# A change to a kernel

A Trainium2 kernel in raw Bass. Each change is traced through the code before it is run; then its result is given, and at the end why.

## The inputs

From the reference program:

~~~python
kernel_name = 'mk_metaformer_d4_conv_nhwc256_r4_ac9c43'
~~~

The reference program's inputs, by name, type and shape:

~~~text
x: float32 [8, 32, 32, 64]
L0_ffn_Wr: float32 [64, 8]
L0_ffn_br: float32 [8]
L0_ffn_ln_g: float32 [8, 64]
L0_ffn_ln_b: float32 [8, 64]
L0_ffn_W1: float32 [8, 64, 256]
L0_ffn_b1: float32 [8, 256]
L0_ffn_W2: float32 [8, 256, 64]
L0_ffn_b2: float32 [8, 64]
L1_conv_w1: float32 [1, 1, 64, 16]
L1_conv_b1: float32 [1, 1, 1, 16]
L1_conv_w2: float32 [3, 3, 64, 16]
L1_conv_b2: float32 [1, 1, 1, 16]
L1_conv_w3: float32 [1, 1, 64, 1]
L1_conv_b3: float32 [1, 1, 1, 1]
L1_ffn_Wr: float32 [64, 8]
L1_ffn_br: float32 [8]
L1_ffn_ln_g: float32 [8, 64]
L1_ffn_ln_b: float32 [8, 64]
L1_ffn_W1: float32 [8, 64, 256]
L1_ffn_b1: float32 [8, 256]
L1_ffn_W2: float32 [8, 256, 64]
L1_ffn_b2: float32 [8, 64]
L2_conv_z1: float32 [64, 16]
L2_conv_z2: float32 [144, 16]
L2_conv_z3: float32 [16, 64]
L2_conv_bn1_bias: float32 [16]
L2_conv_bn1_weight: float32 []
L2_conv_bn2_bias: float32 [16]
L2_conv_bn2_weight: float32 []
L2_conv_bn3_bias: float32 [64]
L2_conv_bn3_weight: float32 []
L2_ffn_router_w: float32 [8, 64]
L2_ffn_w1: float32 [8, 682, 64]
L2_ffn_w2: float32 [8, 64, 682]
L2_ffn_w3: float32 [8, 682, 64]
L3_conv_weights: float32 [32, 32, 32, 32, 2]
L3_conv_pct: float32 [32, 33, 32]
L3_conv_w: float32 [32]
L3_ffn_router_w: float32 [8, 64]
L3_ffn_w1: float32 [8, 682, 64]
L3_ffn_w2: float32 [8, 64, 682]
L3_ffn_w3: float32 [8, 682, 64]
~~~

## The kernel

This version passes the check below. Parts that the changes do not touch are left out, as marked.

~~~python
import math
from contextlib import ExitStack
import numpy as np
import concourse.bass as bass
from concourse import mybir
F32 = mybir.dt.float32
F32R = mybir.dt.float32r
I32 = mybir.dt.int32
ALU = mybir.AluOpType
ACT = mybir.ActivationFunctionType
AX = mybir.AxisListType
P = 128
BATCH, SIDE, CH = 8, 32, 64
# ... lines 14 to 23 left out
class Chain:
    def __init__(self, eng, sem):
        self.eng, self.sem, self.n, self.at = eng, sem, 0, {}
# ... lines 27 to 31 left out
    def link(self, ins, name=None):
        self.mark(ins, name)
        self.eng.wait_ge(self.sem, self.n)
# ... lines 35 to 132 left out
def turn_tensor(nc, pe, k, s, keep, columns):
    def turn(g, slot, first):
# ... lines 135 to 140 left out
        for t in range(GROUP):
            last = nc.tensor.transpose(k.turn_ps[slot][:, t * P:(t + 1) * P],
                                       k.parts[:, slot, t, :, :].rearrange("p a c -> p (a c)"), k.ident[:, :])
# ... lines 144 to 270 left out
    t0, t1 = q * QUARTER_TILES, (q + 1) * QUARTER_TILES
# ... lines 272 to 288 left out
    t0, t1 = q * QUARTER_TILES, (q + 1) * QUARTER_TILES
# ... lines 290 to 305 left out
def keep_running(nc, k, bank, n):
    for _ in range(n):
        nc.tensor.matmul(bank, k.ident[:, :], k.X[:, 0:8, :].rearrange("p t c -> p (t c)"), start=True, stop=True)
def moe_stage(nc, sem, k, name):
# ... lines 310 to 313 left out
    UNITS = 4
# ... lines 315 to 319 left out
    with ExitStack() as ctx:
# ... lines 321 to 341 left out
        up_ps = [ps(f"up_ps{i}") for i in range(UNITS)]
# ... lines 343 to 425 left out
            def add(g):
                dve.wait_ge(turned_back, g + 1)
                x = k.X[:, g * 2 * GROUP:(g + 1) * 2 * GROUP, :]
                nc.vector.tensor_tensor(x, out_ps[:, :].rearrange("p (t c) -> p t c", c=CH), x, ALU.add)\
                    .then_inc(x_added, 1)
# ... lines 431 to 485 left out
        def _(pe):
            def turn(g):
# ... lines 488 to 491 left out
                for i in range(GROUP):
                    tile = 2 * (g * GROUP + i)
                    last = nc.tensor.transpose(up_ps[g % UNITS][:, i * P:(i + 1) * P],
                                               k.D[:, tile:tile + 2, :].rearrange("p t c -> p (t c)"), k.ident[:, :])
# ... lines 496 to 503 left out
            def up_step(g, n):
# ... lines 505 to 508 left out
                for j in range(UNITS):
# ... lines 510 to 512 left out
                    for half, out in halves_of:
                        last = nc.tensor.matmul(up_ps[j][out, :],
# ... lines 515 to 517 left out
            def turn_gates(quarters):
# ... lines 519 to 524 left out
                for q in quarters:
                    last = nc.tensor.transpose(out_ps[:, q * P:(q + 1) * P], ordered[:, q * P:(q + 1) * P],
                                               k.ident[:, :])
# ... lines 528 to 542 left out
            def turn_back(g):
# ... lines 544 to 548 left out
                for i in range(GROUP):
                    last = nc.tensor.transpose(out_ps[:, i * P:(i + 1) * P], total[:, i * P:(i + 1) * P],
                                               k.ident[:, :])
                last.then_inc(turned_back, 1)
            keep_running(nc, k, y_ps[BANKS - 1][:, :], 10)
# ... lines 554 to 563 left out
            keep_running(nc, k, y_ps[BANKS - 1][:, :], 2)
# ... lines 565 to 589 left out
        def _(act):
# ... lines 591 to 607 left out
            for g in range(SUPERS):
                act.wait_ge(turned, g + 1)
                nc.scalar.copy(T[:, g * NTOK:(g + 1) * NTOK], up_ps[g % UNITS][:, :]).then_inc(kept, 1)
            exponents(0)
            act.wait_ge(vec, k.at["b1"])
            for g in range(SUPERS):
                for n in range(steps):
# ... lines 615 to 618 left out
                    for j in range(UNITS):
                        bias_at = p * SQUARES_OF + 2 * c + j // 2
                        act.wait_ge(up_done, UNITS * at + j + 1)
                        nc.scalar.activation(hidden[:, n % 2 * UNITS + j, :], up_ps[j][:, :], ACT.Gelu,
# ... lines 623 to 633 left out
HELD = 26
WEIGHTS = 4
# ... lines 636 to 642 left out
ALL_SLOTS = 2 * TOKENS // BLOCK + SPARES
# ... lines 644 to 649 left out
SLOT_BLOCKS = ALL_SLOTS
# ... lines 651 to 656 left out
WEIGHT_COLS = UP_COLS + (BESIDE + 1) * CH
# ... lines 658 to 680 left out
class RouteMemory:
    def __init__(self, sb):
        self.L, self.marked, self.soft, self.G, self.F, self.S, self.place = (
            sb(n, [P, TILES, E]) for n in ("L", "marked", "soft", "G", "F", "S", "place"))
# ... lines 685 to 687 left out
        self.goes_on = [sb(f"goes_on{h}", [P, E * (t1 - t0)]) for h, (t0, t1) in enumerate(RANGES)]
def sparse_stage(nc, sem, k, name):
    dram = k.dram
    blocks_of_rows = k.slots.rearrange("(b p j) c -> b p j c", p=P, j=SUB)
    with ExitStack() as ctx:
# ... lines 693 to 697 left out
        block_expert, block_place = sb("block_expert", [P, SLOT_BLOCKS], I32), sb("block_place", [P, SLOT_BLOCKS], I32)
        weights = sb("weights", [P, WEIGHTS, WEIGHT_COLS])
# ... lines 700 to 755 left out
        def load_weights(sp, expert, b):
            sp.dma_start(weights[:, b % WEIGHTS, :],
# ... lines 758 to 762 left out
        with ExitStack() as inner:
# ... lines 764 to 784 left out
            def _(dve):
# ... lines 786 to 840 left out
                def place(h):
# ... lines 842 to 855 left out
                    for c, one in enumerate((r.G, r.F)):
# ... lines 857 to 876 left out
                for h, (t0, t1) in enumerate(RANGES):
# ... lines 878 to 905 left out
            def _(sp):
# ... lines 907 to 913 left out
                for b, expert in enumerate(registers(block_expert, 0, WEIGHTS)):
                    load_weights(sp, expert, b)
            @block.tensor
            def _(pe):
                def turn(g):
                    for i, (t0, t1) in enumerate(PARTS):
# ... lines 920 to 923 left out
                    for i in range(GROUP):
                        tile = 2 * (g * GROUP + i)
                        last = nc.tensor.transpose(turn_ps[g % 2][:, i * P:(i + 1) * P],
                                                   k.D[:, tile:tile + 2, :].rearrange("p t c -> p (t c)"),
                                                   k.ident[:, :])
# ... lines 929 to 956 left out
            def _(act):
                def square(i):
                    t0, t1 = PARTS[i]
                    act.wait_ge(vec, k.at[f"centred{i}"])
                    nc.scalar.activation(sq[:, t0:t1, :], k.D[:, t0:t1, :], ACT.Square).then_inc(squared, 1)
                def take_root(i):
                    t0, t1 = PARTS[i]
                    act.wait_ge(vec, k.at[f"var{i}"])
                    nc.scalar.activation(root[:, t0:t1], var[:, t0:t1], ACT.Sqrt, bias=k.eps_t[:, :], scale=1.0 / CH)\
                        .then_inc(rooted, 1)
                def keep(i):
                    t0, t1 = PARTS[i]
                    for g in range(t0 // (2 * GROUP), t1 // (2 * GROUP)):
                        act.wait_ge(turned, g + 1)
                        if g >= 2:
                            act.wait_ge(multiplied, g - 1)
                        nc.scalar.copy(ring[:, g % 2, :], turn_ps[g % 2][:, :]).then_inc(kept, 1)
                def lay_rows(i):
                    t0, t1 = PARTS[i]
                    act.wait_ge(vec, k.at[f"normed{i}"])
                    for c in (0, 1):
                        nc.scalar.copy(rows[c][:, t0:t1, 0:CH], k.D[:, t0:t1, :]).then_inc(rows_set, 1)
                def exponents(h):
                    t0, t1 = RANGES[h]
                    act.wait_ge(vec, k.at[f"shifted{h}"])
                    nc.scalar.activation(r.soft[:, t0:t1, :], r.soft[:, t0:t1, :], ACT.Exp).then_inc(exped, 1)
                    act.wait_ge(vec, k.at[f"second{h}"])
                    nc.scalar.activation(r.g2[:, t0:t1], r.g2[:, t0:t1], ACT.Exp).then_inc(exped, 1)
                square(0)
                square(1)
                take_root(0)
                take_root(1)
                keep(0)
                keep(1)
                lay_rows(0)
                lay_rows(1)
                exponents(0)
                square(2)
                take_root(2)
                square(3)
                keep(2)
                take_root(3)
                keep(3)
                lay_rows(2)
                lay_rows(3)
                exponents(1)
            @block.gpsimd
            def _(pool):
                pool.wait_ge(rows_set, 4)
                for c in (0, 1):
                    pool.wait_ge(vec, k.at[f"slots0{c}"])
                    for tile in range(*RANGES[0]):
                        store_row(0, c, tile)
                pool.wait_ge(rows_set, 8)
        with ExitStack() as inner:
            def sbi(n, shape, dt=F32):
                return inner.enter_context(nc.sbuf_tensor(f"{name}_{n}", shape, dt))
            def psi(n):
                return inner.enter_context(nc.psum_tensor(f"{name}_{n}", [P, 512], F32))
            UPS = len(PARTS_OF_HIDDEN)
            up_ps = [[psi(f"up_ps{w}{i}") for i in (0, 1)] for w in (0, 1)]
            y_ps = [psi(f"y_ps{i}") for i in (0, 1)]
            turn_ps = inner.enter_context(nc.psum_tensor(f"{name}_turned_ps", [P, 2, 512], F32))
            xin = sbi("xin", [P, HELD, SUB, ROW])
            turned = sbi("turned", [P, 2, BLOCK])
            silu = sbi("silu", [P, 2, 2 * BLOCK])
            hidden = sbi("hidden", [P, 2, HIDDEN_COLS])
            y_half = sbi("y_half", [P, 2, P])
            yout = sbi("yout", [P, HELD, SUB, CH])
            x_loaded = [sem(f"{name}_x_loaded{i}") for i in range(HELD)]
            y_stored = [sem(f"{name}_y_stored{i}") for i in range(HELD)]
            x_turned, x_copied, up_done, silu_done, hidden_done = (
                sem(f"{name}_{n}") for n in ("x_turned2", "x_copied", "up_done", "silu_done", "hidden_done"))
            down_done, y_first, y_kept, turned_back, y_ready = (
                sem(f"{name}_{n}") for n in ("down_done", "y_first", "y_kept", "turned_back", "y_ready"))
            halves_of = [slice(h * CH, (h + 1) * CH) for h in (0, 1)]
            OUT = slice(P, P + CH)
            back = [source.rearrange("(p t) c -> p t c", p=P)
                    for source in (k.results[0:TOKENS, :], k.results[TOKENS:2 * TOKENS, :])]
            back_to = (k.D, second)
# ... lines 1037 to 1043 stand in the diff
                def load_x(place, b):
                    if b >= HELD:
                        sp.wait_ge(y_stored[b % HELD], 2 * 16 * (b // HELD))
                    if b in PHASE_AT:
                        i = PHASE_AT.index(b)
                        sp.wait_ge(row_stored[i], 16 * 2 * (LANDED[i][1] - LANDED[i][0]))
                    if b == PHASE_AT[-1]:
                        sp.wait_ge(pads_stored, 16 * E)
                        sp.wait_ge(spares_stored, 16)
                    sp.dma_start(xin[:, b % HELD, :, :].rearrange("p j c -> p (j c)"),
                                 blocks_of_rows[bass.ds(place, 1), :, :, :].rearrange("b p j c -> p (b j c)"))\
                        .then_inc(x_loaded[b % HELD], 16)
                def store_pads():
                    _, ends = nc.values_load_multi_w_load_instructions(
                        pad_slot[0:1, :], engines=(mybir.EngineType.SP,), min_val=0, max_val=(ALL_BLOCKS - 1) * BLOCK,
                        skip_runtime_bounds_check_because="a region holds every token and a block more")
                    for e in range(E):
                        sp.dma_start(k.slots[bass.ds(ends[e], BLOCK), :].rearrange("(p j) c -> p (j c)", j=SUB),
                                     pads[:, e, :, :].rearrange("p j c -> p (j c)")).then_inc(pads_stored, 16)
                for first, end in SPANS:
                    count = end - first
                    if first in PHASE_AT:
                        sp.wait_ge(tabled, PHASE_AT.index(first) + 1)
                    places, experts = registers(block_place, first, count), registers(block_expert, first, count)
                    for b in range(first, end):
                        if b >= WEIGHTS:
                            sp.wait_ge(down_done, b - WEIGHTS + 1)
                            load_weights(sp, experts[b - first], b)
# ... lines 1072 to 1082 stand in the diff
                for i in range(1, last):
                    for tile in range(*LANDED[i]):
                        for c in (0, 1):
                            store_row(i, c, tile)
                to_store = [(c, tile) for tile in range(*LANDED[last]) for c in (0, 1)]
                for b in range(SLOT_BLOCKS):
                    for c, tile in to_store[3 * b:3 * b + 3]:
                        store_row(last, c, tile)
                    pool.wait_ge(y_ready, b + 1)
                    for j in range(SUB):
                        nc.gpsimd.indirect_dma_start(
                            k.results,
                            bass.IndirectOffsetOnAxis(xin[:, b % HELD, j, CH + 1:CH + 2].bitcast(I32), 0),
                            yout[:, b % HELD, j, :], None).then_inc(y_stored[b % HELD], 16)
            @block.tensor
            def _(pe):
                def turn_x(b):
                    pe.wait_ge(x_loaded[b % HELD], 16 * (b // HELD + 1))
                    if b >= 4:
                        pe.wait_ge(y_ready, b - 3)
                    for j in range(SUB):
                        for t, tokens in enumerate(halves_of):
                            for copy in halves_of:
                                last = nc.tensor.matmul(turn_ps[copy, t, j * CH:(j + 1) * CH], xin[tokens, b % HELD, j, 0:CH],
                                                        k.ident[tokens, tokens], start=True, stop=True)
                    last.then_inc(x_turned, 1)
                def up(b, c):
                    n = UPS * b + c
                    if n >= 2:
                        pe.wait_ge(hidden_done, n - 1)
                    first, end = PARTS_OF_HIDDEN[c]
                    for at in range(first, end, BLOCK):
                        for w, inputs in enumerate(halves_of):
                            for side, out in enumerate(halves_of):
                                whole = at < BESIDE * BLOCK
                                square = at // BLOCK * 2 + side if whole else SQUARES - 1
                                tokens = slice(0, BLOCK) if whole else slice(side * P, (side + 1) * P)
                                width = BLOCK if whole else P
                                last = nc.tensor.matmul(up_ps[w][n % 2][out, at - first:at - first + width],
                                                        weights[inputs, b % WEIGHTS, square * CH:(square + 1) * CH],
                                                        turned[inputs, b % 2, tokens], start=True, stop=True)
                    last.then_inc(up_done, 1)
                def downs(b, first, end):
                    if first == 0 and b >= 1:
                        pe.wait_ge(y_kept, b)
                    for s in range(first, end):
                        if s % 2 == 0:
                            pe.wait_ge(hidden_done, UPS * b + s // 2 + 1)
                        col = UP_COLS + s * CH
                        for r, inputs in enumerate(halves_of):
                            for j, out in enumerate(halves_of):
                                at = s * BLOCK + j * P
                                nc.tensor.matmul(y_ps[r][out, 0:P], weights[inputs, b % WEIGHTS, col:col + CH],
                                                 hidden[inputs, b % 2, at:at + P], start=(s == 0),
                                                 stop=(s == BESIDE - 1 and r != j))
                    if end == BESIDE:
                        col, at = UP_COLS + BESIDE * CH, BESIDE * BLOCK
                        for r, rows in enumerate(halves_of):
                            last = nc.tensor.matmul(y_ps[r][rows, 0:P], weights[rows, b % WEIGHTS, col:col + CH],
                                                    hidden[rows, b % 2, at:at + P], start=False, stop=True)
                        last.then_inc(down_done, 1)
                def turn_back(b):
                    pe.wait_ge(y_kept, b + 1)
                    if b >= 1:
                        pe.wait_ge(y_ready, b)
                    pe.wait_ge(x_copied, min(b + 4, SLOT_BLOCKS))
                    for j, inputs in enumerate(halves_of):
                        for t, tokens in enumerate(halves_of):
                            last = nc.tensor.matmul(turn_ps[tokens, j, OUT], y_half[inputs, b % 2, tokens],
                                                    k.ident[inputs, inputs], start=True, stop=True)
                    last.then_inc(turned_back, 1)
                turn_x(0)
                for b in range(SLOT_BLOCKS):
                    pe.wait_ge(x_copied, b + 1)
                    pe.wait_ge(w_loaded[b % WEIGHTS], 16 * (b // WEIGHTS + 1))
                    up(b, 0)
                    if b >= 1:
                        downs(b - 1, 0, 2)
                    up(b, 1)
                    if b >= 1:
                        downs(b - 1, 2, BESIDE)
                    if b + 1 < SLOT_BLOCKS:
                        turn_x(b + 1)
                    up(b, 2)
                    if b >= 2:
                        turn_back(b - 2)
# ... lines 1169 to 1174 stand in the diff
                    act.wait_ge(x_turned, b + 1)
                    nc.scalar.copy(turned[:, b % 2, :].rearrange("p (j t i) -> p t j i", j=SUB, t=2),
                                   turn_ps[:, :, 0:P].rearrange("p t (j i) -> p t j i", j=SUB))\
                        .then_inc(x_copied, 1)
                def keep_first(b):
                    act.wait_ge(down_done, b + 1)
                    if b >= 2:
                        act.wait_ge(turned_back, b - 1)
                    nc.scalar.copy(y_half[:, b % 2, :], y_ps[0][:, 0:P]).then_inc(y_first, 1)
                copy_x(0)
                for b in range(SLOT_BLOCKS):
                    for c, (first, end) in enumerate(PARTS_OF_HIDDEN):
                        n = UPS * b + c
                        if c == 2:
                            if b >= 1:
                                keep_first(b - 1)
                            if b + 1 < SLOT_BLOCKS:
                                copy_x(b + 1)
                        act.wait_ge(up_done, n + 1)
                        if n >= 2:
                            act.wait_ge(hidden_done, n - 1)
# ... lines 1196 to 1201 stand in the diff
                    dve.wait_ge(y_first, b + 1)
                    nc.vector.tensor_tensor(y_half[:, b % 2, :], y_ps[1][:, 0:P], y_half[:, b % 2, :], ALU.add)\
                        .then_inc(y_kept, 1)
                def gate(b):
                    dve.wait_ge(turned_back, b + 1)
                    if b >= HELD:
                        dve.wait_ge(y_stored[b % HELD], 2 * 16 * (b // HELD))
                    nc.vector.tensor_tensor(yout[:, b % HELD, :, :], turn_ps[:, :, OUT],
                                            xin[:, b % HELD, :, CH].unsqueeze(2).to_broadcast([P, SUB, CH]),
                                            ALU.mult).then_inc(y_ready, 1)
                ch = Chain(dve, vec)
                ch.n = k.chained
                for b in range(SLOT_BLOCKS):
                    for c, (first, end) in enumerate(PARTS_OF_HIDDEN):
                        n = UPS * b + c
                        if c == 2 and b >= 1:
                            keep_y(b - 1)
                        dve.wait_ge(silu_done, n + 1)
                        if c == 0 and b >= 2:
                            dve.wait_ge(down_done, b - 1)
                        nc.vector.tensor_tensor(hidden[:, b % 2, first:end], silu[:, n % 2, 0:end - first],
                                                up_ps[1][n % 2][:, 0:end - first], ALU.mult).then_inc(hidden_done, 1)
                    if b >= 2:
                        gate(b - 2)
                    if b < 4 * (len(PHASES) - 1):
                        (count_blocks, take_blocks, table_experts, table_places)[b % 4](ch, 1 + b // 4)
# ... lines 1228 to 1244 stand in the diff
        self.me, self.eng, self.sems = me, eng, sems
        self.count = dict.fromkeys(sems, 0)
    def at(self, engine):
        return engine, self.count[engine]
    def step(self, engine, issue, need=()):
        if self.me == engine:
            for other in self.sems:
                n = max([v for e, v in need if e == other], default=0)
                if n > 0:
                    self.eng.wait_ge(self.sems[other], n)
        self.count[engine] += 1
        if self.me == engine:
            issue().then_inc(self.sems[engine], 1)
        return engine, self.count[engine]
class Centred:
    PER = TILES // 4
    def __init__(self, nc, turns, k, sb):
        self.nc, self.t, self.k = nc, turns, k
        self.sq, self.mean, self.var, self.root, self.rstd = sb
    @staticmethod
    def memory(sb):
        return (sb("sq", [P, TILES, CH]), *(sb(n, [P, TILES]) for n in ("mean", "var", "root", "rstd")))
    def tiles(self, x, q):
        return x[:, q * self.PER:(q + 1) * self.PER]
    def cube(self, x, q):
        return x[:, q * self.PER:(q + 1) * self.PER, :]
    def wide(self, x, q):
        return self.tiles(x, q).unsqueeze(2).to_broadcast([P, self.PER, CH])
    def vector(self, issue, *need):
        return self.t.step("vector", issue, [self.t.at("vector"), *need])
    def centre(self, q):
        nc, k = self.nc, self.k
        self.vector(lambda: nc.vector.tensor_reduce(self.tiles(self.mean, q), self.cube(k.X, q), AX.X, ALU.add))
        centred = self.vector(lambda: nc.vector.scalar_tensor_tensor(
            self.cube(k.D, q), self.wide(self.mean, q), -1.0 / CH, self.cube(k.X, q), ALU.mult, ALU.add))
        squared = self.t.step("scalar", lambda: nc.scalar.activation(self.cube(self.sq, q), self.cube(k.D, q),
                                                                     ACT.Square), [centred])
        return centred, squared
    def variance(self, q, squared):
        return self.vector(lambda: self.nc.vector.tensor_reduce(self.tiles(self.var, q), self.cube(self.sq, q), AX.X,
                                                                ALU.add), squared)
    def deviation(self, t0, t1):
        return self.t.step("scalar", lambda: self.nc.scalar.activation(
            self.root[:, t0:t1], self.var[:, t0:t1], ACT.Sqrt, bias=self.k.eps_c[:, :], scale=1.0 / CH),
            [self.t.at("vector")])
    def reciprocal(self, t0, t1, rooted):
        return self.vector(lambda: self.nc.vector.reciprocal(self.rstd[:, t0:t1], self.root[:, t0:t1]), rooted)
def dct_stage(nc, sem, k):
    QUADS = 4
    CG = CH // QUADS
    BANKS_OF = CG // 4
    with ExitStack() as ctx:
        def sb(n, shape, dt=F32):
            return ctx.enter_context(nc.sbuf_tensor(f"dct_{n}", shape, dt))
        def psum(n):
            return ctx.enter_context(nc.psum_tensor(f"dct_{n}", [P, 4, P], F32))
        memory = Centred.memory(sb)
        normed = sb("normed", [P, B2, CH, SIDE])
        cols = sb("cols", [P, B2, CG, P])
        over_w, over_h = sb("over_w", [P, P]), sb("over_h", [P, SIDE])
        w_ps = [psum(f"w_ps{i}") for i in range(4)]
        h_ps = [psum(f"h_ps{i}") for i in range(4)]
        loaded = sem("dct_loaded")
        turns = {e: sem(f"dct_{e}_step") for e in ("vector", "scalar", "tensor")}
        block = ctx.enter_context(nc.Block())
        @block.sync
        def _(sp):
            sp.dma_start(over_w[:, :], k.dram["dct_over_w"]).then_inc(loaded, 16)
            sp.dma_start(over_h[:, :], k.dram["dct_over_h"]).then_inc(loaded, 16)
        def dct(me, eng):
            t = Turns(me, eng, turns)
            n = Centred(nc, t, k, memory)
            def scale(q):
                b2, h0 = q // 2, q % 2 * 16
                return n.vector(lambda: nc.vector.tensor_tensor(
                    normed[:, b2, :, h0:h0 + 16].rearrange("p c t -> p t c"), n.cube(k.D, q), n.wide(n.rstd, q),
                    ALU.mult))
            copied = {}
            def over_width(b2, q, ready):
                j = BANKS_OF * b2 + q
# ... lines 1325 to 1362 left out
            if me == "tensor":
                eng.wait_ge(loaded, 32)
# ... lines 1365 to 1386 left out
def sht_stage(nc, sem, k):
    M8, M4, L8, L4 = 8, 4, 8, 4
    RI = 2
# ... lines 1390 to 1393 left out
    with ExitStack() as ctx:
# ... lines 1395 to 1399 left out
        back = sb("back", [P, M8, B2, M4, RI * SIDE])
# ... lines 1401 to 1410 left out
        def load_mix(eng, m8):
            eng.dma_start(mix[:, m8 % WRING, 1:], dram["sht_weights"][m8]).then_inc(mix_loaded[m8 % WRING], 16)
# ... lines 1413 to 1416 left out
        with ExitStack() as inner:
# ... lines 1418 to 1452 left out
            def fourier_first(me, eng):
                t = Turns(me, eng, turns)
                n = Centred(nc, t, k, memory)
                kept, multiplied, taken = {}, {}, {}
                def turn(j, centred):
                    def issue():
                        for i in range(GROUP):
                            at = 2 * (GROUP * j + i)
                            last = nc.tensor.transpose(turn_ps[j % 2][:, i * P:(i + 1) * P],
                                                       k.D[:, at:at + 2, :].rearrange("p t c -> p (t c)"),
                                                       k.ident[:, :])
# ... lines 1464 to 1484 left out
                if me == "tensor":
                    eng.wait_ge(dft_loaded, 16)
# ... lines 1487 to 1528 left out
        with ExitStack() as inner:
# ... lines 1530 to 1553 left out
            def _(sp):
                def read_back(r):
# ... lines 1556 to 1560 left out
                    for b4 in range(B4):
                        sp.dma_start(back[b4 * SIDE:(b4 + 1) * SIDE, m0:m1].rearrange("p m b q n -> p m (b q n)"),
# ... lines 1563 to 1627 left out
            def _(pe):
# ... lines 1629 to 1655 left out
                def latitudes(m8):
                    for r, chunks in enumerate(READS):
# ... lines 1658 to 1663 left out
                    for m4 in range(M4):
                        last = nc.tensor.matmul(lat_ps[m8 % 2][:, m4].rearrange("p a b c -> p a (b c)"),
                                                inverse_leg[:, M4 * m8 + m4, :], back[:, m8, :, m4, :],
                                                start=True, stop=True)
                    last.then_inc(lat_done, 1)
                def turn(j):
# ... lines 1670 to 1672 left out
                    for i in range(4):
                        last = nc.tensor.transpose(
                            turn_ps[j % 2][:, i, :],
                            lat[:, b2, o + 2 * i:o + 2 * i + 2].rearrange("p a b c -> p (a b c)"), k.ident[:, :])
# ... lines 1677 to 1703 left out
def dconv_stage(nc, sem, k):
# ... lines 1705 to 1710 left out
    with ExitStack() as ctx:
# ... lines 1712 to 1716 left out
        after = sb("after", [P, B2, ROWS2, B4, SIDE])
# ... lines 1718 to 1752 left out
        def dconv(me, eng):
            t = Turns(me, eng, turns)
# ... lines 1755 to 1783 left out
            def turn(m, scaled):
                def issue():
                    for i in range(GROUP):
                        at = 2 * (GROUP * m + i)
                        last = nc.tensor.transpose(turn_ps[m % 2][:, i * P:(i + 1) * P],
                                                   k.D[:, at:at + 2, :].rearrange("p t c -> p (t c)"), k.ident[:, :])
# ... lines 1790 to 1794 left out
            def compose(i, ready):
                turned = pe(lambda: nc.tensor.transpose(map_ps[:, 0:P], scan[:, :, :].rearrange("p a c -> p (a c)"),
                                                        k.ident[:, :]), ready)
# ... lines 1798 to 1806 left out
            if me == "vector":
                eng.wait_ge(zeroed, 8)
            if me == "scalar":
                eng.wait_ge(zeroed, 8)
            eng.wait_ge(small_loaded, 16 * N_SMALL)
# ... lines 1812 to 1837 left out
            turned = pe(lambda: nc.tensor.transpose(map_ps[:, 0:P], scan[:, :, :].rearrange("p a c -> p (a c)"),
                                                    k.ident[:, :]), ready)
# ... lines 1840 to 1863 left out
            def conv(a):
                _, _, slot, bank = where(a)
                def issue():
                    for n, (source, dx) in enumerate((source, dx) for source in (0, 1) for dx in range(3)):
# ... lines 1868 to 1975 left out
            if me == "tensor":
                eng.wait_ge(conv_loaded, 32)
# ... lines 1978 to 2019 left out
CMID = 16
def beta(n):
    return math.exp(math.lgamma(n / 2.0) + math.lgamma(0.5) - math.lgamma(n / 2.0 + 0.5))
class Ball:
# ... lines 2024 to 2048 left out
    def drop(self, *aps):
        for ap in aps:
            for i, t in enumerate(self.k.scalars):
# ... lines 2052 to 2092 left out
        last = [first(h) for h in range(pieces)]
# ... lines 2094 to 2115 left out
        self.ts(t, t, 1.0, ALU.add, need=[one])
# ... lines 2117 to 2126 left out
        A, S, B = ALU.add, ALU.mult, ALU.subtract
# ... lines 2128 to 2250 left out
    def midpoint_sums(self, V, weight, lam, bias, bY, cols, w1):
# ... lines 2252 to 2259 left out
        summed = self.pe(issue, self.t.at("vector"))
# ... lines 2261 to 2264 left out
        masked = self.tt(k.spread[0:8, :, :], across[0:8, :].rearrange("p (t c) -> p t c", c=c), k.blocks[0:8, :, :],
                         ALU.mult, summed)
# ... lines 2267 to 2273 left out
    def combine(self, V, cy, al, be, q, rn, bias, mu):
# ... lines 2275 to 2283 left out
        for h in (0, 1):
            def issue(h=h):
                for i in range(4):
                    last = self.nc.tensor.transpose(k.banks[h][0:40, i * P:(i + 1) * P], k.coefs[:, 4 * h + i, :],
                                                    k.ident[:, :])
# ... lines 2289 to 2326 left out
def hyper_stage(nc, sem, k):
# ... lines 2328 to 2335 left out
    with ExitStack() as ctx:
# ... lines 2337 to 2393 left out
        def hyper(me, eng):
            def run_on(n):
                if me == "tensor":
                    keep_running(nc, k, sums_ps[:, :], n)
            t = Turns(me, eng, turns)
# ... lines 2399 to 2411 left out
            def turn(j, centred):
                def issue():
                    for i in range(GROUP):
                        at = 2 * (GROUP * j + i)
                        last = nc.tensor.transpose(turn_ps[j % 2][:, i * P:(i + 1) * P], flat(k.D[:, at:at + 2, :]),
                                                   k.ident[:, :])
# ... lines 2418 to 2431 left out
            eng.wait_ge(zeroed, 6 if me in ("scalar", "vector") else 2)
            eng.wait_ge(first_loaded, 16)
            squared = b.act(sq1[:, :], z1[:, :], ACT.Square)
            summed = b.pe(lambda: nc.tensor.matmul(k.sum_ps[:, 0:2 * CMID], k.ones[:, :], sq1[:, :],
# ... lines 2436 to 2442 left out
            rooted = b.act(zn1, zn1, ACT.Sqrt, b.ts(zn1, k.sum_ps[:, 0:2 * CMID], TINY, ALU.max, need=[summed]))
# ... lines 2444 to 2466 left out
            if me == "vector":
                eng.wait_ge(loaded, LOADS)
# ... lines 2469 to 2489 left out
            if me == "scalar":
                eng.wait_ge(loaded, LOADS)
# ... lines 2492 to 2506 left out
            summed = b.pe(issue, wide)
            zn2, zn3 = two_zn[:, 1, 0:CMID], two_zn[:, 2, :]
            b.ts(zn2, k.sum_ps[:, 128:128 + CMID], TINY, ALU.max, need=[summed])
# ... lines 2510 to 2579 left out
        def convolve(b, sums, patched, factor, n, rec_root):
            t = b.t
            sum_copied_after = nc.tensor
            turned_sums = b.pe(lambda: nc.tensor.transpose(sums_ps[0:TILES, 0:P], sums, k.ident[:, :]), patched)
# ... lines 2584 to 2588 left out
            for h in HALVES:
                def issue(h=h):
                    for i in range(GROUP):
                        at = EIGHT * (GROUP * h + i)
                        last = nc.tensor.transpose(work_ps[h][:, i * P:(i + 1) * P], flat(V16[:, at:at + EIGHT, :]),
                                                   k.ident[:, :])
# ... lines 2595 to 2608 left out
            for h in HALVES:
# ... lines 2610 to 2625 left out
                if h == 0:
                    sums_back = b.pe(lambda: nc.tensor.transpose(sums_ps[:, 2 * P:2 * P + TILES],
                                                                 eights[0:TILES, 0, :], k.ident[0:TILES, 0:TILES]),
# ... lines 2629 to 2633 left out
            for h in HALVES:
                def issue(h=h):
                    for i in range(GROUP):
                        last = nc.tensor.transpose(turn_ps[h][:, i * P:(i + 1) * P],
                                                   W1[:, EIGHT * h + 2 * i:EIGHT * h + 2 * i + 2, :]
                                                   .rearrange("p t c -> p (t c)"), k.ident[:, :])
# ... lines 2640 to 2648 left out
        def third(b, scaled):
            t = b.t
            kept, done = [], []
            for h in HALVES:
                def issue(h=h):
                    for i in range(GROUP):
                        at = EIGHT * (GROUP * h + i)
                        last = nc.tensor.transpose(work_ps[h][:, i * P:(i + 1) * P], flat(V16[:, at:at + EIGHT, :]),
                                                   k.ident[:, :])
# ... lines 2658 to 2678 left out
def program(nc, dram, scratch, slots, results, gate_rows, out):
    with ExitStack() as ctx:
        def sb(n, shape, dt=F32):
            return ctx.enter_context(nc.sbuf_tensor(n, shape, dt))
        def sem(n):
            return ctx.enter_context(nc.semaphore(n))
        k = Core(dram, scratch, slots, results, gate_rows)
        k.X = sb("X", [P, TILES, CH])
        k.D = sb("D", [P, TILES, CH])
        k.ident = sb("ident", [P, P])
# ... lines 2689 to 2691 left out
        with nc.Block() as block:
            @block.sync
            def _(sp):
                sp.dma_start(k.X[:, :, :], dram["x"]).then_inc(x_loaded, 16)
                sp.dma_start(k.ident[:, :], dram["ident"]).then_inc(x_loaded, 16)
# ... lines 2697 to 2727 left out
def shape_constants():
    eye = np.eye(P, dtype=np.float32)
    c = {"ident": eye, "fold": np.concatenate([eye[:CH, :CH]] * 2)}
# ... lines 2731 to 2766 left out
def lay_out(i):
# ... lines 2768 to 2800 left out
    for row_out in (0, 1):
        for scan in range(4):
# ... lines 2803 to 2805 left out
            for g in range(scan):
                for block, row_in in enumerate((0, 1, -1, 2)):
# ... lines 2808 to 2864 left out
~~~

## The check

Each version is built for the chip and then run in the instruction-level simulator with its race detector on. The run must end, and the outputs must be finite and agree with the reference within bounds. A version can fail by a data race, a semaphore race, a deadlock, NaN or inf, wrong values, a read of memory that it has not written, or a refusal by the build. The simulator fills memory that was never written with NaN and refuses most reads of bytes that still belong to an earlier tile. The race detector takes semaphore waits and drains, with what follows from them, as order. Queue order serves between TensorE's matmuls and transposes, except in the row-tile case below; on another engine it does not order a compute instruction's write after an earlier compute instruction's read, whatever the distance. It also counts as data races, when nothing orders them, two engines on one PSUM bank and 32-partition quadrant, reads included; two matmuls from different row tiles of one tiling mode into one bank and quadrant; and two Pool instructions in which different Q7 cores both read or both write the same 16 partitions, the cores being counted from each operand's start partition. A wait on an engine's compute instruction covers its earlier compute instructions. Most reads of SBUF or PSUM bytes last written under another tensor's name are refused, padding included.

## Change 1, to the kernel above

~~~diff
--- before.py
+++ after.py
@@ -1037,7 +1037,12 @@
             TAIL = 8
             tail = [(i * TILES // TAIL, (i + 1) * TILES // TAIL) for i in range(TAIL)]
             tail_back = [sem(f"{name}_tail_back{i}") for i in range(TAIL)]
-            summed = [sem(f"{name}_summed{c}") for c in (0, 1)]
+            summed, paired = [sem(f"{name}_summed{c}") for c in (0, 1)], sem(f"{name}_paired")
+            def load_tail(eng, c):
+                for b in range(HELD):
+                    eng.wait_ge(y_stored[b], 2 * 16 * len(range(b, SLOT_BLOCKS, HELD)))
+                for i, (t0, t1) in enumerate(tail):
+                    eng.dma_start(back_to[c][:, t0:t1, :], back[c][:, t0:t1, :]).then_inc(tail_back[i], 16)
             block = inner.enter_context(nc.Block())
             @block.sync
             def _(sp):
@@ -1072,11 +1077,7 @@
                         load_x(places[b - first], b)
                     if first == 0:
                         store_pads()
-                for b in range(HELD):
-                    sp.wait_ge(y_stored[b], 2 * 16 * len(range(b, SLOT_BLOCKS, HELD)))
-                for i, (t0, t1) in enumerate(tail):
-                    for c in (0, 1):
-                        sp.dma_start(back_to[c][:, t0:t1, :], back[c][:, t0:t1, :]).then_inc(tail_back[i], 16)
+                load_tail(sp, 0)
             @block.gpsimd
             def _(pool):
                 last = len(LANDED) - 1
@@ -1169,6 +1170,18 @@
                 downs(SLOT_BLOCKS - 1, 0, BESIDE)
                 turn_back(SLOT_BLOCKS - 2)
                 turn_back(SLOT_BLOCKS - 1)
+                for _ in range(16):
+                    nc.tensor.matmul(up_ps[0][0][:, :], k.ident[:, :], weights[:, 0, 0:512], start=True, stop=True)
+                for i in range(1, TAIL, 2):
+                    t0, t1 = tail[i]
+                    pe.wait_ge(tail_back[i], 32)
+                    for c in (0, 1):
+                        last = nc.tensor.matmul(up_ps[1][i // 2 % 2][:, :], k.ident[:, :],
+                                                back_to[c][:, t0:t1, :].rearrange("p t c -> p (t c)"),
+                                                start=(c == 0), stop=(c == 1))
+                    last.then_inc(paired, 1)
+                    if i + 4 < TAIL:
+                        pe.wait_ge(summed[1], i + 1)
             @block.scalar
             def _(act):
                 def copy_x(b):
@@ -1196,6 +1209,7 @@
                         nc.scalar.activation(silu[:, n % 2, 0:end - first], up_ps[0][n % 2][:, 0:end - first],
                                              ACT.Silu).then_inc(silu_done, 1)
                 keep_first(SLOT_BLOCKS - 1)
+                load_tail(act, 1)
             @block.vector
             def _(dve):
                 def keep_y(b):
@@ -1228,17 +1242,17 @@
                 keep_y(SLOT_BLOCKS - 1)
                 gate(SLOT_BLOCKS - 2)
                 gate(SLOT_BLOCKS - 1)
-                n = 0
-                def add(t0, t1):
-                    for c in (0, 1):
-                        if c:
-                            dve.wait_ge(summed[0], n + 1)
-                        nc.vector.tensor_tensor(k.X[:, t0:t1, :], k.X[:, t0:t1, :], back_to[c][:, t0:t1, :], ALU.add)\
-                            .then_inc(summed[c], 1)
                 for i, (t0, t1) in enumerate(tail):
-                    n = i
-                    dve.wait_ge(tail_back[i], 32)
-                    add(t0, t1)
+                    x = k.X[:, t0:t1, :]
+                    if i % 2:
+                        dve.wait_ge(paired, i // 2 + 1)
+                        both = up_ps[1][i // 2 % 2][:, :].rearrange("p (t c) -> p t c", c=CH)
+                        nc.vector.tensor_tensor(x, x, both, ALU.add).then_inc(summed[1], 1)
+                    else:
+                        dve.wait_ge(tail_back[i], 32)
+                        nc.vector.tensor_tensor(x, x, back_to[0][:, t0:t1, :], ALU.add).then_inc(summed[0], 1)
+                        dve.wait_ge(summed[0], i // 2 + 1)
+                        nc.vector.tensor_tensor(x, x, back_to[1][:, t0:t1, :], ALU.add).then_inc(summed[1], 1)
                 dve.wait_ge(summed[1], TAIL)
 class Turns:
     def __init__(self, me, eng, sems):
~~~

### Trace

1. The hunks in order.
   - Setup adds semaphore `paired` and helper `load_tail(eng, c)`, which waits on `y_stored` and loads `back_to[c]` with increments on `tail_back[i]`.
   - SP replaces its two-source loop with `load_tail(sp, 0)`.
   - PE gains 16 filler matmuls into `up_ps[0][0]`, then pair sums for i = 1, 3, 5, 7 into `up_ps[1][0]` and `up_ps[1][1]`.
   - ACT gains `load_tail(act, 1)`.
   - DVE adds PSUM sums for odd i. For even i it keeps two SBUF adds, with new counts on `summed[0]`.

2. Shapes. TOKENS is 8*32*32 = 8192, so TILES is 64. With TAIL = 8, each range holds 8 tiles, and 8*64 = 512 fp32 columns fill one 2 KiB bank. `psi` gives `[P, 512]`, so `up_ps[1][...][:, :]` matches the moving operand `"p t c -> p (t c)"`. The DVE view `"p (t c) -> p t c"` is `[128, 8, 64]`, the same as `x`. The definition of `second` is left out; the printed uses treat it as `[P, TILES, CH]`. A dense layout makes the rearrange legal, and nothing printed shows another layout.

3. Do the tail loads start too early? `load_tail` waits for every b in 0..25 until `y_stored[b]` reaches `2 * 16 * len(range(b, SLOT_BLOCKS, HELD))`. Pool issues SUB scatters per block, each +16, and SUB must be 2 because BLOCK is 256 over 128 partitions. The target is therefore the full total, and no partial mix can meet it. ACT makes these waits itself and does not lean on SP. Both DRAM reads of `k.results` follow all scatters.

4. Does `tail_back[i]`, shared by two queues, allow an early pass? SP adds 16 for c = 0 and ACT adds 16 for c = 1, so the total is 32. Both waiters use 32. The Trainium skill's DMA page says an intermediate value does not identify which bytes landed, but here 32 is the entire sum. Each semaphore is used for one i only, so no later increment can fill the count.

5. Can ACT stall something by waiting? Its last compute is `keep_first(SLOT_BLOCKS - 1)`, which gives `y_first`. DVE `keep_y` then gives `y_kept`, PE `turn_back` gives `turned_back`, `gate` gives `y_ready`, and Pool stores. None of these needs ACT after `keep_first`. PE issues both last `turn_back` calls before any tail wait, and DVE issues both last gates before its tail. The chain reaches the final `y_stored` values, so ACT is released.

6. Filler matmuls write all of `up_ps[0][0]`. Could ACT still be reading it in a Silu? PE's `turn_back(SLOT_BLOCKS - 1)` waits `y_kept` ≥ SLOT_BLOCKS. That increment comes from `keep_y(SLOT_BLOCKS - 1)`, issued on DVE after every hidden product. Product n waited `silu_done` ≥ n + 1, so all Silu reads are finished. The same wait covers DVE's own reads of `up_ps[1][0]` and `up_ps[1][1]`, since a wait on an engine's instruction covers earlier ones.

7. Is there a row-tile hazard? Earlier `up` matmuls used 64-row inputs, w = 0 or 1, into these banks; the new ones use all 128 rows. The earlier ones raised `up_done`, which ACT waited on before `silu_done`, hence before `y_kept`. Semaphores order the old writes before the new ones. Within the new code every matmul is one full-array tile, so queue order serves.

8. Filler operands: `weights[:, 0, 0:512]`. Slot 0 is filled by `load_weights` for each b with b % 4 == 0, on a destination starting `weights[:, b % WEIGHTS, :`. PE waited `w_loaded[0]` for the last such b inside its loop, and no later load exists. The third hidden part begins after two parts of 512 columns, so the weights row is wider than 512: six 64-column down blocks add to at least eight up squares. The result in `up_ps[0][0]` is never read afterwards.

9. PE pair loop by hand.
   - i = 1: wait `tail_back[1]` 32, `k.D` with start, `second` with stop, bank `up_ps[1][0]`, `paired` = 1; then wait `summed[1]` ≥ 2.
   - i = 3: bank `up_ps[1][1]`, `paired` = 2, wait `summed[1]` ≥ 4.
   - i = 5: 5 // 2 % 2 = 0, bank 0, `paired` = 3, no wait because 9 < 8 is false.
   - i = 7: bank 1, `paired` = 4.

10. DVE by hand.
   - i = 0: two adds, `summed[0]` 1, `summed[1]` 1.
   - i = 1: wait `paired` 1, `summed[1]` 2.
   - i = 2: `summed[0]` 2 waited as `i // 2 + 1` = 2, `summed[1]` 3.
   - i = 3: `paired` 2, `summed[1]` 4.
   - i = 4: `summed[0]` 3.
   - i = 5: `paired` 3.
   - i = 6: `summed[0]` 4.
   - i = 7: `paired` 4, `summed[1]` 8, which equals `TAIL` in the final wait.

   Is there a cycle? PE's wait for 2 needs DVE i = 0 and 1, which need only `tail_back[0]` and `paired` 1, already issued. The wait for 4 needs `paired` 2, issued before it. No cycle forms.

11. Bank reuse. PE i = 5 overwrites bank 0, last read by DVE i = 1; `summed[1]` ≥ 4 implies that read is complete. PE i = 7 overwrites bank 1, read by DVE i = 3, whose completion is the fourth increment itself. While DVE reads bank 0 for i = 5, PE may write bank 1, which is a different bank. DVE reads only after `paired`, attached to the second matmul, and the first precedes it on PE. No collision remains.

12. Values. `start=(c == 0)` clears the whole bank's bits over all four quadrants and the second matmul accumulates. The identity gives D + second, and X is added after, which differs from before only in rounding. Partitions with NaN would spread through zero products, but every row of both halves of `k.results` is a token's expert output, which the old adds also consumed. Operands are fp32, as in `turn_x`.

13. Engine legality: the odd add has one SBUF and one PSUM input, within the one-PSUM-input rule, and writes SBUF in place. The even second add reads X after the `summed[0]` wait. Tail slices are disjoint, so odd and even adds never share bytes. ACT may issue a plain DMA; the skill lists ACT as an HWDGE issuer. Every tail load is waited on, even i by DVE and odd i by PE.

14. Semaphore space: one more semaphore is taken. The total cannot be formed from the printed lines, because many lines are left out. One more is a small growth.

15. Weighing. No fault was found. The riskiest new access is PE's rewrite of `up_ps[1][0]` at i = 5, closed by `pe.wait_ge(summed[1], i + 1)` at i = 1, together with the first overwrite of the `up_ps` banks, closed by `pe.wait_ge(y_kept, b + 1)` in the last `turn_back`. What remains uncertain is the hidden layout of `second` and the semaphore total. The forecast is a pass.

Verdict before the run: it passes the check (chance of passing: 90 in 100).

### Result

The version passed the check. It also gave the right result on a Trainium2 chip.

## Why change 1 passed

A near version failed with a data race:

~~~text
RaceCondition: Single-core race (core 0)
WRITE(X) without proper synchronization with prior op READ(X) which is PE instruction #7069, but this WRITE is only synchronized with PE instructions through #7053.
Prior Instruction I-16707 :  PE Matmult out=[dt.float32@ffn2_up_ps00_set:[[512, 128], [1, 512]]] in=[dt.float32@X_set:[[4096, 128], [1, 512]], dt.float32@ident_set:[[128, 128], [1, 128]]] start_tensor_calc=True stop_tensor_calc=True tile_size=(128, 128) tile_position=(0, 0) 
[cut]
~~~

From that version to this one:

~~~diff
--- before.py
+++ after.py
@@ -1171,5 +1171,6 @@
                 turn_back(SLOT_BLOCKS - 2)
                 turn_back(SLOT_BLOCKS - 1)
-                keep_running(nc, k, up_ps[0][0][:, :], 16)
+                for _ in range(16):
+                    nc.tensor.matmul(up_ps[0][0][:, :], k.ident[:, :], weights[:, 0, 0:512], start=True, stop=True)
                 for i in range(1, TAIL, 2):
                     t0, t1 = tail[i]
~~~

The easiest place to break was the run of 16 filler matmuls after the last `turn_back`. In the near version, `keep_running` reads `k.X[:, 0:8, :]`. DVE's first tail add, i = 0, writes exactly `k.X[:, t0:t1, :]` = tiles 0 to 7. It waits only on `tail_back[0]`, whose chain back through `y_stored`, `y_ready` and `turned_back` reaches the last `turn_back` on PE. The fillers come after that and raise nothing. The message fits: the read is PE instruction #7069, the write is ordered only through #7053, and the 16 instructions #7054 to #7069 match the 16 fillers, so the read named is the last of them. It names the output `ffn2_up_ps00_set` and the input `X_set`; the writer is likely the i = 0 add.

Here the fillers read `weights[:, 0, 0:512]`. PE has already waited `w_loaded` for the last slot 0 block, and no printed line writes `weights` later, so no later write can meet the read. The filler output bank is free because `pe.wait_ge(y_kept, b + 1)` comes after every Silu and hidden product. The pair matmuls are ordered by `paired`, and bank 0's reuse by `summed[1]`.

The deciding rule is the check's: a write must be ordered after another engine's earlier read by semaphore waits or drains, with what follows from them. Being later in time is not enough.

The trace in hindsight. Step 8 decided it: it found who writes the fillers' operand and that "no later load exists", while step 6 freed their output bank. Step 8's "six 64-column down blocks" rests on the left-out `BESIDE`, so that count is a guess; the shape of `second` in step 2 and the semaphore total in step 14 also rest on left-out lines. The pass shows that the 512-column slice fits the weights row, that the shape of `second` serves and that the semaphores suffice; it does not show that the down blocks number six. The counts in steps 9 and 10 recount correctly: PE waits for 2 and 4, `paired` reaches 4, `summed[0]` 4, `summed[1]` 8. Step 15 ranked bank reuse as riskiest and did not name the fillers' input, where the near version broke.

To carry over. When matmuls whose result is discarded are added to keep TensorE busy, check their input as well as their output bank: find the next write of those bytes on any engine or DMA queue and the semaphore that orders it after the read, or choose bytes that are not written again.
